# A change to a kernel

A Trainium2 kernel in raw Bass. Each change is traced through the code before it is run; then its result is given, and at the end why.

## The inputs

From the reference program:

~~~python
kernel_name = 'mk_prb_d4_jaxref_r8_c8f0d7'
~~~

The reference program's inputs, by name, type and shape:

~~~text
L0_attn_hidden_states: float32 [4, 1024, 256]
L0_attn_w_qkv: float32 [768, 256]
L0_attn_b_qkv: float32 [768]
L0_ffn_Wsh_up: float32 [2, 256, 128]
L0_ffn_Wsh_down: float32 [2, 128, 256]
L0_ffn_Wrt_up: float32 [16, 256, 128]
L0_ffn_Wrt_down: float32 [16, 128, 256]
L0_ffn_W_router: float32 [256, 16]
L1_attn_wq: float32 [256, 256]
L1_attn_wk: float32 [256, 256]
L1_attn_wv: float32 [256, 256]
L1_attn_wo: float32 [256, 256]
L1_attn_lq1: float32 [32]
L1_attn_lk1: float32 [32]
L1_attn_lq2: float32 [32]
L1_attn_lk2: float32 [32]
L1_ffn_gate_cp: float32 [2033]
L1_ffn_up_cp: float32 [2033]
L1_ffn_down_cp: float32 [2033]
L2_attn_norm1_w: float32 [256]
L2_attn_norm1_b: float32 [256]
L2_attn_norm2_w: float32 [256]
L2_attn_norm2_b: float32 [256]
L2_attn_time_decay: float32 [256]
L2_attn_time_faaaa: float32 [256]
L2_attn_Wr: float32 [256, 256]
L2_attn_Wk: float32 [256, 256]
L2_attn_Wv: float32 [256, 256]
L2_attn_Wo: float32 [256, 256]
L2_attn_time_mix_r: float32 [1, 1, 256]
L2_attn_time_mix_k: float32 [1, 1, 256]
L2_attn_time_mix_v: float32 [1, 1, 256]
L2_attn_Wcr: float32 [256, 256]
L2_attn_Wck: float32 [256, 768]
L2_attn_Wcv: float32 [768, 256]
L2_attn_cm_mix: float32 [1, 1, 256]
L2_ffn_w_gate_up: float32 [2048, 256]
L2_ffn_w_proj: float32 [256, 1024]
L3_attn_w_qkv: float32 [768, 256]
L3_attn_b_qkv: float32 [768]
L3_attn_w_out: float32 [256, 256]
L3_attn_b_out: float32 [256]
L3_ffn_gate_w: float32 [8, 256]
L3_ffn_w_up: float32 [704, 256]
L3_ffn_w_gate: float32 [704, 256]
L3_ffn_w_down: float32 [256, 704]
L3_ffn_up_A: float32 [8, 16, 256]
L3_ffn_up_B: float32 [8, 704, 16]
L3_ffn_gate_A: float32 [8, 16, 256]
L3_ffn_gate_B: float32 [8, 704, 16]
L3_ffn_down_A: float32 [8, 16, 704]
L3_ffn_down_B: float32 [8, 256, 16]
~~~

## The kernel

This version passes the check below. Parts that the changes do not touch are left out, as marked.

~~~python
import concourse.bass as bass
from concourse import mybir
from contextlib import ExitStack, contextmanager
import numpy as np
F32 = mybir.dt.float32
F16 = mybir.dt.float16
BF16 = mybir.dt.bfloat16
F32R = mybir.dt.float32r
U32 = mybir.dt.uint32
ALU = mybir.AluOpType
ACT = mybir.ActivationFunctionType
AX = mybir.AxisListType
RMAX = bass.bass_isa.ReduceOp.max
RADD = bass.bass_isa.ReduceOp.add
B, S, D = 4, 1024, 256
P = 128
H = P // 2
NT = S // P
KD = D // P
CH = 512
NC = S // CH
TC = CH // P
HD = 16
NM = 16
LN_EPS = 1e-5
RMS_EPS = 1.1920929e-07
# ... lines 27 to 32 stand in the diff
M3 = -(-H3 // P)
LAMBDA_INIT = 0.2
NSEG = 6
GROUP = 64
ARENA = 49584
QT = 256
# ... lines 39 to 44 stand in the diff
def stage(nc, *names, pool=False):
    with ExitStack() as ctx:
        sems = [ctx.enter_context(nc.semaphore(n)) for n in names]
        with nc.Block(no_gpsimd_drain=not pool) as block:
            yield (block, *sems)
        for s in sems:
            nc.sync.sem_clear(s)
        nc.all_engine_barrier(sem_only=True)
class Steps:
    def __init__(self, engine, sem):
        self.engine, self.sem, self.count = engine, sem, 0
    def __call__(self, instruction):
        self.count += 1
        instruction.then_inc(self.sem, 1)
        self.engine.wait_ge(self.sem, self.count)
# ... lines 60 to 64 left out
def tiles_of(dram):
    return dram.rearrange("b (t p) n -> p (b t) n", p=P)
def fetch_next(sp, m, src, batch):
    sp.sem_clear(m.x_in)
# ... lines 69 to 74 stand in the diff
        sp.dma_start(tiles_of(dst)[:, bass.ds(batch * NT + t, TC), :], m.acc[:, t:t + TC, :]).then_inc(m.stored[t // TC], 16)
class Arena:
    def __init__(self, tensor, start=0):
        self.tensor, self.at = tensor, start
    def take(self, *dims, dtype=F32):
        n = int(np.prod(dims))
        words = n if dtype in (F32, F32R, U32) else -(-n // 2)
        ap = self.tensor[:, self.at:self.at + words]
        self.at += words
        assert self.at <= self.tensor.shape[1], self.at
# ... lines 85 to 103 stand in the diff
                nonlocal n
                pool.affine_select(out=out, in_=out, compare_op=compare, fill=fill, base=base, pattern=pattern,
                                   channel_multiplier=channel_multiplier).then_inc(selected, 1)
                n += 1
                pool.wait_ge(selected, n)
# ... lines 109 to 116 left out
            for last in (H - 1, P - 1):
                place(m.mask_row[:, 1, H:P], ALU.not_equal, 0.0, -last, [[0, H]])
                place(m.mask_row[:, 1, 0:H], ALU.not_equal, 1.0, -last, [[0, H]])
# ... lines 120 to 125 stand in the diff
            dve.wait_ge(selected, 1)
            dve.tensor_copy(m.ident_h[:, :], m.ident[:, :])
            dve.tensor_copy(m.ident_b[:, :], m.ident[:, :])
        @block.sync
        def _(sp):
            sp.dma_start(m.x[:, :, :], rows(io.x[0])).then_inc(m.x_in, 16)
            for c in range(NC):
                sp.dma_start(m.sums[B, c * CH:(c + 1) * CH, :], io.x[B, c * CH:(c + 1) * CH, :]).then_inc(m.stored[c], 16)
            n = 0
            for i, (cos, sin) in enumerate(((io.cos0, io.sin0), (io.cos3, io.sin3))):
# ... lines 136 to 141 stand in the diff
        @block.sync
        def _(sp):
            for i in range(0, len(early), 2):
                sp.dma_start(*early[i]).then_inc(early_in[i] if isinstance(early_in, list) else early_in, 16)
            if fetch is not None:
                sp.wait_ge(m.x_in, 16)
                sp.sem_clear(m.x_in)
                sp.dma_start(m.x[:, :, :], rows(fetch[0])).then_inc(m.x_in, 16)
            for dst, src in late[0::2]:
                sp.dma_start(dst, src).then_inc(late_in, 16)
        @block.scalar
        def _(act):
            for i in range(1, len(early), 2):
                act.dma_start(*early[i]).then_inc(early_in[i] if isinstance(early_in, list) else early_in, 16)
            for dst, src in late[1::2]:
                act.dma_start(dst, src).then_inc(late_in, 16)
class Normalisation:
    SEMAPHORES = ("src_in", "stats", "std_in", "std_done", "rstd_in", "normed", "tile_turned", "pair_stored")
    def __init__(self, m, src, dst, dst_t, sems, fetched=False, bias=None, scale_w=None, scale_b=None, after=None):
        self.m, self.src, self.dst, self.dst_t, self.fetched, self.bias = m, src, dst, dst_t, fetched, bias
        self.scale_w, self.scale_b = scale_w, scale_b
        self.after = after
        self.bank = 4 if after is None else 0
# ... lines 165 to 170 left out
    def vector(self, dve, weights=None):
# ... lines 172 to 193 left out
    def tensor(self, pe):
        for t in range(NT):
            pe.wait_ge(self.normed, t + 1)
            for k in range(KD):
                at = (2 * k + t % 2) * P
                last = pe.transpose(self.m.ps[:, self.bank + t // 2, at:at + P], self.dst[:, t, k * P:(k + 1) * P],
                                    self.m.ident[:, :])
            last.then_inc(self.turned, 1)
# ... lines 202 to 226 left out
        def _(dve):
            norm.vector(dve)
        @block.tensor
        def _(pe):
            norm.tensor(pe)
        @block.scalar
        def _(act):
            norm.scalar(act)
# ... lines 235 to 238 left out
        first = Normalisation(m, m.acc, f.xn, m.xn_t, sems[:n], fetched=True)
# ... lines 240 to 242 left out
        def _(dve):
            first.vector(dve)
            second.vector(dve)
        @block.tensor
        def _(pe):
            first.tensor(pe)
            second.tensor(pe)
        @block.scalar
        def _(act):
            first.scalar(act)
            second.scalar(act)
        @block.gpsimd
        def _(pool):
            pool.memset(f.h_t[:, :, 0:1], 0.0)
# ... lines 257 to 264 left out
    half = HD // 2
# ... lines 266 to 405 left out
class MaximumPass:
    SEMAPHORES = ("score_pair_in", "score_pair_out", "max_steps", "max_split", "max_rows_set_0", "max_rows_set_1")
    def __init__(self, m, a, sems):
        self.m, self.a, self.maps = m, a, 4
        self.pair_in, self.pair_out, self.steps, self.split_done, *self.rows_set = sems
        self.step_count = 0
        self.items, self.done = [], {}
# ... lines 413 to 423 left out
        self.banks, self.share = [], {}
    def share_out(self, slots, group):
        total = 0.0
        for key, number, banks in slots:
# ... lines 428 to 435 left out
    def tensor_item(self, pe, n):
# ... lines 437 to 441 left out
        before = [i for i in range(n) if self.banks[i] == self.banks[n]]
# ... lines 443 to 450 left out
        _, g, j, qt, c = self.items[n]
# ... lines 452 to 454 left out
        if diag:
            for i in range(2):
                for odd in range(2):
                    half = slice(H * odd, H * odd + H)
                    pe.matmul(out[:, odd, w - P + H * i:w - P + H * i + H], m.mask_row[half, i, :],
                              m.mask_col[half, i, half], start=(i == 0), stop=False, skip_group_check=True)
        for odd in range(2):
            half = slice(H * odd, H * odd + H)
# ... lines 463 to 465 left out
    def step(self, dve, instruction):
        self.step_count += 1
        instruction.then_inc(self.steps, 1)
        dve.wait_ge(self.steps, self.step_count)
    def tensor_share(self, pe, key):
        for n in self.share.get(key, ()):
            self.tensor_item(pe, n)
    def vector_share(self, dve, key):
        for n in self.share.get(key, ()):
            self.vector_item(dve, n)
    def vector_start(self, dve):
        self.step(dve, dve.memset(self.a.mp[:, :, :, :], NEG))
    def vector_item(self, dve, n):
        a, out = self.a, self.pair_banks(n)
        dve.wait_ge(self.pair_in, n + 1)
        if self.items[n][0] == "turn":
            g = self.items[n][1]
            if g >= 2:
                dve.wait_ge(self.rows_set[g % 2], 16 * self.maps * (g // 2))
# ... lines 485 to 487 left out
        _, g, j, qt, c = self.items[n]
        w = min(CH, (qt + 1) * P - c * CH)
        dve.reduce_max(a.mp[:, 2 * j:2 * j + 2, qt, c], out[:, :, 0:w], AX.X).then_inc(self.pair_out, 1)
        if n in self.done:
            dve.wait_ge(self.pair_out, n + 1)
            mt = a.mt[:, g % 2, :, :].rearrange("p t (h s) -> p h t s", s=2)
# ... lines 494 to 511 stand in the diff
    units = [(c, g, kt) for c in range(NC) for g in range(groups) for kt in range(TC * (c + 1))]
    n_units = len(units)
    last_of = [max(n for n, u in enumerate(units) if u[:2] == (c, g)) for c in range(NC) for g in range(groups)]
# ... lines 515 to 527 left out
    def on_diagonal(n):
        return units[n][2] // TC == units[n][0]
    def first_query(n):
        c, g, kt = units[n]
# ... lines 532 to 539 stand in the diff
                fetch_next(sp, m, fetch, batch)
            if store is not None:
                store_sums(sp, m, store, batch, added)
        @block.tensor
        def _(pe):
            def score(v):
# ... lines 546 to 549 left out
                if v >= 2:
                    pe.wait_ge(exped, v - 1)
                for odd in range(2):
                    half = slice(H * odd, H * odd + H)
# ... lines 554 to 573 left out
            def turn(t, half):
# ... lines 575 to 636 left out
        def _(dve):
            step = Steps(dve, steps)
            keep = m.tri[:, :].unsqueeze(1).broadcast_to([P, 2, P])
            def add(t):
                dve.wait_ge(projected, t + 1)
                dve.scalar_tensor_tensor(m.acc[:, t, :], m.ps[:, project_bank(t), D:2 * D], out_scale, m.acc[:, t, :],
                                         ALU.mult, ALU.add).then_inc(added, 1)
# ... lines 644 to 648 left out
            def give(t, half):
# ... lines 650 to 654 left out
                sums = m.ps[:, turn_bank(u), :].rearrange("p (h c) -> p h c", c=width)
# ... lines 656 to 667 left out
                else:
# ... lines 669 to 678 left out
                    dve.tensor_tensor(y, y, a.z[:, half, :], ALU.subtract).then_inc(given, 1)
# ... lines 680 to 685 left out
                    add(t)
            def keep_sums(unit):
                dve.wait_ge(summed, last_of[unit] + 1)
# ... lines 689 to 695 stand in the diff
                    if on_diagonal(n):
                        dve.wait_ge(exped, v + 1)
                        diag = a.p[:, v % ring, :, q0:q0 + P]
# ... lines 699 to 707 left out
def attention_memory(m, ar, heads, vd, groups, ring):
# ... lines 709 to 718 left out
        a.mp = ar.take(4, NT, 2)
# ... lines 720 to 722 left out
    base = ar.at
# ... lines 724 to 732 left out
    a.xn = pre.take(NT, D)
# ... lines 734 to 738 left out
    ar = Arena(data)
    f.inter = ar.take(3, CH)
    f.gate = ar.take(2, CH)
    ar = Arena(parts)
# ... lines 743 to 745 left out
def gated_ffn(nc, m, f, wg, wu, wd, rms, batch, store):
    ni = F1 // P
    units = NC * ni
    with stage(nc, "x_high", "x_low", "upped", "silued", "gated", "high", "low", "square_even", "square_odd", "summed",
# ... lines 750 to 759 left out
        def _(sp):
            store_sums(sp, m, store, batch, added)
# ... lines 762 to 894 left out
        if rms:
            @block.gpsimd
            def _(pool):
                for n in range(units):
# ... lines 899 to 908 left out
                        pool.wait_ge(square_odd, n // 2 + 1)
                    if i >= 1:
                        if i >= 2:
# ... lines 912 to 933 stand in the diff
        if part == 0:
            self.step = Steps(dve, self.steps)
            lg = m.ps[:, 1, 0:NT * E_RT].rearrange("p (t e) -> p t e", e=E_RT)
            dve.wait_ge(self.logits, 1)
            self.step(dve.reduce_max(mx, lg, AX.X))
            dve.tensor_tensor(f.prob[:, :, :], lg, spread(), ALU.subtract).then_inc(self.shifted, 1)
        step = self.step
        if part == 1:
            dve.wait_ge(self.exped, 1)
# ... lines 943 to 945 left out
            for t in range(NT):
                dve.max(f.top[:, t, :], f.prob[:, t, :]).then_inc(self.steps, 1)
            step.count += NT
        if part == 2:
            dve.wait_ge(self.steps, step.count)
            for t in range(NT):
                dve.max_index(f.idx[:, t, :], f.top[:, t, :], f.prob[:, t, :]).then_inc(self.steps, 1)
            step.count += NT
# ... lines 954 to 1050 stand in the diff
               pool=True) as \
            (block, windows_in, basis_in_0, basis_in_1, formed, steps, turned, stored, split):
        basis_in = (basis_in_0, basis_in_1)
        basis_gu = io.basis.rearrange("s (t p) n -> t p s n", p=P)
        basis_d = io.basis.rearrange("s (h p c) n -> h c p s n", p=P, c=4)
        tiles = [("gu", t) for t in range(nt)] + [("d", t) for t in range(nt)]
        units = []
        for n, (kind, t) in enumerate(tiles):
# ... lines 1059 to 1065 left out
        def _(sp):
            for i, win in enumerate((io.win_gate, io.win_up)):
                sp.dma_start(f.win[:, i, :, :], rows(win)).then_inc(windows_in, 16)
            for h in range(KD):
                sp.dma_start(f.win[:, 2, 4 * h:4 * h + 4, :],
                             io.win_down.rearrange("(h p c) s -> h p c s", p=P, c=4)[h]).then_inc(windows_in, 16)
# ... lines 1072 to 1103 left out
        def _(act):
            for i, (n, win, out) in enumerate(units):
                act.wait_ge(turned, i + 1)
                turned_w = m.ps[:, i % 2, 0:D].rearrange("p (k n) -> p k n", k=KD)
                if i >= 2:
                    act.wait_ge(split, i - 1)
                act.activation(out[0], turned_w, ACT.Copy).then_inc(stored, 1)
                act.activation(f.whole[:, i % 2, :, :], turned_w, ACT.Copy).then_inc(stored, 1)
        @block.gpsimd
        def _(pool):
            for i, (n, win, out) in enumerate(units):
                pool.wait_ge(stored, 2 * (i + 1))
                pool.tensor_tensor(out[1], f.whole[:, i % 2, :, :], out[0].bitcast(F32), ALU.subtract).then_inc(split, 1)
# ... lines 1117 to 1120 left out
        def _(sp):
            for i, src in enumerate((io.lq1, io.lk1, io.lq2, io.lk2)):
                sp.dma_start(f.lqk[:, i, :], src.partition_broadcast(P)).then_inc(lam_in, 16)
# ... lines 1124 to 1134 left out
        def _(act):
            act.wait_ge(dots, 1)
            act.activation(m.small[:, 2:4], m.small[:, 0:2], ACT.Exp).then_inc(exped, 1)
# ... lines 1138 to 1187 left out
        def _(act):
            for u in range(len(outs)):
                act.wait_ge(turned, u + 1)
                act.activation(outs[u], m.ps[:, u % 4, :].bitcast(BF16)[:, 0:4 * P].rearrange("p (i n) -> p i n", n=P),
                               ACT.Copy).then_inc(stored, 1)
# ... lines 1193 to 1195 left out
        def _(dve):
            dve.wait_ge(*weights)
            dve.tensor_scalar(w.omix[:, :, :], w.mix[:, :, :], -1.0, 1.0, ALU.mult, ALU.add)
        @block.scalar
        def _(act):
            act.wait_ge(*weights)
            act.activation(w.decay[:, :], w.td[:, :], ACT.Exp).then_inc(steps, 1)
            act.wait_ge(steps, 1)
            act.activation(w.decay[:, :], w.decay[:, :], ACT.Exp, scale=-1.0)
            act.activation(w.bonus[:, :], w.tf[:, :], ACT.Exp)
# ... lines 1206 to 1218 left out
        def _(sp):
            fetch_next(sp, m, fetch, batch)
# ... lines 1221 to 1364 left out
        def _(pool):
            pool.wait_ge(maxes, 1)
            pool.partition_all_reduce(f.red_all[:, 0:2], f.red[:, 0:2], P, RMAX).then_inc(maxes_all, 1)
            pool.wait_ge(sums, 1)
            pool.partition_all_reduce(f.red_all[:, 2:4], f.red[:, 2:4], P, RADD).then_inc(sums_all, 1)
# ... lines 1370 to 1404 left out
        units = NQ * M3
        tiles = QT // P
        slots = []
# ... lines 1408 to 1411 left out
        mp = MaximumPass(m, a, max_sems)
# ... lines 1413 to 1440 left out
                        mp.tensor_share(pe, ("first", n))
# ... lines 1442 to 1476 left out
                        mp.tensor_share(pe, ("down", q))
# ... lines 1478 to 1534 left out
            def add(q):
                mp.vector_share(dve, ("down", q))
                dve.wait_ge(downed, q + 1)
                for j in range(tiles):
                    t = q * tiles + j
                    dve.tensor_tensor(m.acc[:, t, :], m.acc[:, t, :], m.ps[:, 3, j * D:(j + 1) * D],
                                      ALU.add).then_inc(added, 1)
# ... lines 1542 to 1571 left out
        def _(sp):
            fetch_next(sp, m, fetch, batch)
            mp.sync_rows(sp)
def program(nc, io, out):
    with ExitStack() as ctx:
        def sb(name, shape, dt=F32):
            return ctx.enter_context(nc.sbuf_tensor(name, shape, dt))
        m = Memory()
        m.ps = ctx.enter_context(nc.psum_tensor("ps", [P, 8, CH], F32))
        m.x = sb("x_next", [P, NT, D])
        m.sums = nc.dram_tensor("sums", (B + 1, S, D), F32, kind="Internal").ap()
        m.x_in = ctx.enter_context(nc.semaphore("next_in"))
        m.stored = [ctx.enter_context(nc.semaphore(f"sums_stored_{c}")) for c in range(NC)]
        m.ident = sb("ident", [P, P])
        m.ident_h = sb("ident_h", [P, P], F16)
        m.ident_b = sb("ident_b", [P, P], BF16)
        m.mask_row = sb("mask_row", [P, 2, P], BF16)
# ... lines 1589 to 1594 stand in the diff
        m.sin = sb("sin", [P, 2, NT, HD])
# ... lines 1596 to 1602 stand in the diff
        early_done, late_done = 0, 0
        @contextmanager
        def place(name, words, dt=F32):
            with nc.sbuf_tensor(name, [P, words], dt) as tensor:
                yield tensor
        def start(arena):
            ar = Arena(arena)
            m.acc = ar.take(NT, D)
            m.xn_t = ar.take(KD, S)
            return ar
        with place("arena0", ARENA) as arena:
# ... lines 1614 to 1643 stand in the diff
            ar = start(arena)
            wqkv = ar.take(KD, 3 * D)
            wo = ar.take(KD, D)
            turn = (ar.take(2 * NM * HD), ar.take(2 * NM * HD))
# ... lines 1648 to 1675 left out
        rest = ARENA - fixed - split
        with place("arena2", fixed) as arena, place("weights2", split, F32R) as parts:
# ... lines 1678 to 1688 left out
            late = [(w.wr, rows(io.wr2)), (w.wk, rows(io.wk2)), (w.wv, rows(io.wv2)), (w.wo, rows(io.wo2)),
# ... lines 1690 to 1791 left out
            def _(sp):
                for chunk_stored in m.stored:
                    sp.wait_ge(chunk_stored, 16)
# ... lines 1795 to 1814 left out
def lay_out(v):
    v = {k: np.asarray(x) for k, x in v.items()}
    t = np.ascontiguousarray
    x = v["L0_attn_hidden_states"]
    o = {"x": np.concatenate([x, np.zeros_like(x[:1])])}
    h = np.arange(NM)[:, None] * 3 * HD + np.arange(HD)[None, :]
# ... lines 1821 to 1828 stand in the diff
    o["cos3"], o["sin3"] = rotation_tables(1.0, S)
    for n in "qkvo":
        o[f"w{n}1"] = t(v[f"L1_attn_w{n}"].T)
# ... lines 1832 to 1838 left out
    for n, key in (("mix_r", "time_mix_r"), ("mix_k", "time_mix_k"), ("mix_v", "time_mix_v"), ("mix_c", "cm_mix"),
                   ("td", "time_decay"), ("tf", "time_faaaa"), ("n1w", "norm1_w"), ("n1b", "norm1_b"),
                   ("n2w", "norm2_w"), ("n2b", "norm2_b")):
# ... lines 1842 to 1865 left out
def kernel(**inputs):
# ... lines 1867 to 1870 left out
    io = Memory()
    io.__dict__.update({n: nc.dram_tensor(n, a.shape, mybir.dt.from_np(a.dtype), kind="ExternalInput").ap()
# ... lines 1873 to 1877 left out
~~~

## The check

Each version is built for the chip and then run in the instruction-level simulator with its race detector on. The run must end, and the outputs must be finite and agree with the reference within bounds. A version can fail by a data race, a semaphore race, a deadlock, NaN or inf, wrong values, a read of memory that it has not written, or a refusal by the build. The simulator fills memory that was never written with NaN and refuses most reads of bytes that still belong to an earlier tile.

## Change 1, to the kernel above

~~~diff
--- before.py
+++ after.py
@@ -27,6 +27,8 @@
 NEG = -1.0e30
 KEEP = 3.0e38
 E_SH, E_RT, F0 = 2, 16, 128
+SLOT_TILES = 2 * NT + E_RT
+EXPERT = 2 * KD * F0
 F1 = 1024
 F2 = 768
 H3, E3, R3 = 704, 8, 16
@@ -39,6 +41,9 @@
 NQ = S // QT
 MIXED = M3 + 4
 M_ROW = 48
+LEAD = 2
+COMBINED = 15
+WAITING = 20
 class Memory:
     pass
 @contextmanager
@@ -69,6 +74,9 @@
     for chunk_stored in m.stored:
         sp.sem_clear(chunk_stored)
     sp.dma_start(m.x[:, :, :], tiles_of(src)[:, bass.ds(batch * NT + NT, NT), :]).then_inc(m.x_in, 16)
+def forget(pool, done):
+    pool.dma_reset(range(done.num, done.num + 1))
+    pool.sem_clear(done)
 def store_sums(sp, m, dst, batch, added):
     for t in range(0, NT, TC):
         sp.wait_ge(added, t + TC)
@@ -85,19 +93,28 @@
         return view(ap if dtype == ap.dtype else ap.bitcast(dtype), *dims)
 def rows(dram, p=P):
     return dram.rearrange("(k p) n -> p k n", p=p)
-def setup_constants(nc, m, io):
-    with stage(nc, "cleared", "selected", "psum_cleared", "tables_in", pool=True) as (block, cleared, selected, psum_cleared, tables_in):
+def setup_constants(nc, m, f, io):
+    with stage(nc, "cleared", "selected", "psum_cleared", "tables_in", "zeroed", pool=True) as \
+            (block, cleared, selected, psum_cleared, tables_in, zeroed):
         @block.gpsimd
         def _(pool):
             pool.memset(m.ident[:, :], 0.0).then_inc(cleared, 1)
             pool.memset(m.mask_row[:, :, :], 0.0).then_inc(cleared, 1)
             pool.memset(m.mask_col[:, :, :], 0.0).then_inc(cleared, 1)
             pool.memset(m.tri[:, :], KEEP).then_inc(cleared, 1)
+            pool.memset(f.before[:, :], 1.0).then_inc(cleared, 1)
+            pool.memset(f.ones[:, :], 1.0)
+            pool.memset(f.zeros[:, :], 0.0).then_inc(zeroed, 1)
+            pool.iota(f.full_tiles[:, :, :], [[0, E_RT], [P, NT]], base=0, channel_multiplier=0,
+                      allow_small_or_imprecise_dtypes=True)
+            pool.iota(f.tile_number[:, :, :], [[1, SLOT_TILES], [0, E_RT]], base=0, channel_multiplier=0,
+                      allow_small_or_imprecise_dtypes=True)
             pool.memset(m.ones_col[:, :], 1.0)
+            pool.memset(m.ones_row[:, :], 1.0)
             pool.iota(m.iota16[:, :], [[1, 16]], base=0, channel_multiplier=0, allow_small_or_imprecise_dtypes=True)
             pool.iota(m.iota_x[:, :], [[1, E3], [0, R3]], base=0, channel_multiplier=0,
                       allow_small_or_imprecise_dtypes=True)
-            pool.wait_ge(cleared, 4)
+            pool.wait_ge(cleared, 5)
             pool.affine_select(out=m.ident[:, :], in_=m.ident[:, :], compare_op=ALU.not_equal, fill=1.0,
                                base=0, pattern=[[-1, P]], channel_multiplier=1).then_inc(selected, 1)
             def place(out, compare, fill, base, pattern, channel_multiplier=1):
@@ -120,6 +137,8 @@
                 place(m.mask_col[:, 1, :], ALU.not_equal, NEG, -last, [[0, P]])
             pool.affine_select(out=m.tri[:, :], in_=m.tri[:, :], compare_op=ALU.is_ge, fill=0.0,
                                base=0, pattern=[[1, P]], channel_multiplier=-1).then_inc(selected, 1)
+            pool.affine_select(out=f.before[:, :], in_=f.before[:, :], compare_op=ALU.is_ge, fill=0.0,
+                               base=-1, pattern=[[1, P]], channel_multiplier=-1).then_inc(selected, 1)
         @block.vector
         def _(dve):
             dve.memset(m.ps[:, :, :], 0.0).then_inc(psum_cleared, 1)
@@ -136,6 +155,9 @@
                 sp.dma_start(m.cos[:, i, :, :], rows(cos)).then_inc(tables_in, 16)
                 sp.dma_start(m.sin[:, i, :, :], rows(sin)).then_inc(tables_in, 16)
                 n += 2
+            sp.wait_ge(zeroed, 1)
+            sp.dma_start(m.slots_x.rearrange("(i p) d -> p i d", p=P),
+                         f.zeros[:, :].unsqueeze(1).broadcast_to([P, SLOT_TILES, D])).then_inc(m.slots_zeroed, 16)
             sp.wait_ge(tables_in, 16 * n)
 def load_weights(nc, m, early, early_in, late=(), late_in=None, fetch=None):
     with stage(nc) as (block,):
@@ -494,18 +516,23 @@
             self.step(dve, dve.tensor_reduce(a.mf[:, :, :], a.mp[:, :, :, :], AX.X, ALU.max, negate=True))
             self.step(dve, dve.tensor_copy(mt[:, :, :, 0], a.mf[:, :, :]))
             dve.tensor_tensor(mt[:, :, :, 1], a.mf[:, :, :], mt[:, :, :, 0], ALU.subtract).then_inc(self.split_done, 1)
-    def sync_rows(self, sp):
-        for n, item in enumerate(self.items):
-            if item[0] == "turn":
-                g = item[1]
+    def sync_share(self, sp, key):
+        for n in self.share.get(key, ()):
+            if self.items[n][0] == "turn":
+                g = self.items[n][1]
                 sp.wait_ge(self.pair_out, n + 1)
                 for h in range(self.maps):
                     r0 = M_ROW + 64 * (h % 2)
                     sp.dma_start(self.a.q[r0:r0 + 2, (g * self.maps + h) // 2, :],
                                  self.a.mrow[2 * h:2 * h + 2, g % 2, :]).then_inc(self.rows_set[g % 2], 16)
+    def sync_end(self, sp):
         for rows_set in self.rows_set:
             sp.wait_ge(rows_set, 16 * NM // 2)
-def attention(nc, m, a, maps, width, wout, out_scale, batch, fetch=None, store=None):
+    def sync_rows(self, sp):
+        for key in self.share:
+            self.sync_share(sp, key)
+        self.sync_end(sp)
+def attention(nc, m, a, maps, width, wout, out_scale, batch, fetch=None, store=None, routed=None):
     groups, pairs = NM // maps, maps // 2
     ring = a.p.shape[1]
     lag = 2
@@ -532,8 +559,20 @@
         return max(kt * P, c * CH) - c * CH
     diagonals = [sum(on_diagonal(i) for i in range(n)) for n in range(n_units + 1)]
     with stage(nc, "scored", "exped", "masked", "summed", "evac", "turned", "steps", "given", "y_turned", "y_stored",
-               "projected", "added") as \
+               "projected", "added", pool=routed is not None) as \
             (block, scored, exped, masked, summed, evac, turned, steps, given, y_turned, y_stored, projected, added):
+        if routed is not None:
+            @block.gpsimd
+            def _(pool):
+                forget(pool, m.scattered)
+                for made_stored in m.made_stored:
+                    pool.wait_ge(made_stored, 16 * SLOT_TILES // 8)
+                for t in range(NT):
+                    for r in range(2):
+                        pool.indirect_dma_start(routed.back[:, r, t, :], None, m.slots_y[:, :],
+                                                bass.IndirectOffsetOnAxis(routed.slot[:, r, t:t + 1], 0)
+                                                ).then_inc(m.combined_in, 16)
+                pool.wait_ge(m.combined_in, 16 * 2 * NT)
         @block.sync
         def _(sp):
             if fetch is not None:
@@ -689,7 +728,15 @@
                 if unit >= places:
                     dve.wait_ge(turned, halves * TC)
                 dve.tensor_copy(a.o[:, unit % places, :], m.ps[:, unit % 2, :]).then_inc(evac, 1)
+            def combine(t):
+                for r in range(2):
+                    step(dve.scalar_tensor_tensor(m.acc[:, t, :], routed.back[:, r, t, :], routed.top[:, t, r:r + 1],
+                                                  m.acc[:, t, :], ALU.mult, ALU.add))
             for block in range(n_blocks + lag):
+                if routed is not None and block == COMBINED:
+                    dve.wait_ge(m.combined_in, 16 * 2 * NT)
+                if routed is not None and 0 <= block - COMBINED < NT:
+                    combine(block - COMBINED)
                 for v in range(2 * block, 2 * block + 2) if block < n_blocks else ():
                     n = v // pairs
                     q0 = first_query(n)
@@ -912,22 +959,38 @@
                             pool.wait_ge(summed, adds(n - 1))
                         pool.tensor_tensor(f.acc[:, c, :], f.acc[:, c, :], f.sq[:, n % 2, :], ALU.add).then_inc(summed, 1)
 class Routing:
-    SEMAPHORES = ("logits", "route_steps", "shifted", "exped")
-    PARTS = 4
+    SEMAPHORES = ("logits", "route_steps", "shifted", "exped", "chosen", "ranked", "tiles_known", "placed")
+    PARTS = 5
     def __init__(self, m, f, w_router, sems):
         self.m, self.f, self.w_router = m, f, w_router
-        self.logits, self.steps, self.shifted, self.exped = sems
-    def tensor(self, pe):
+        (self.logits, self.steps, self.shifted, self.exped, self.chosen, self.ranked, self.tiles_known,
+         self.placed) = sems
+    def tensor_logits(self, pe):
         m = self.m
         for t in range(NT):
             for k in range(KD):
                 last = pe.matmul(m.ps[:, 1, t * E_RT:(t + 1) * E_RT], m.xn_t[:, k, t * P:(t + 1) * P],
                                  self.w_router[:, k, :], start=(k == 0), stop=(k == KD - 1))
         last.then_inc(self.logits, 1)
+    def tensor_ranks(self, pe, bank):
+        m, f = self.m, self.f
+        self.bank = bank
+        pe.wait_ge(self.chosen, 1)
+        flat = f.chosen[:, :, :].rearrange("p t e -> p (t e)")
+        pe.matmul(m.ps[:, bank, 0:NT * E_RT], f.before[:, :], flat, start=True, stop=False, skip_group_check=True)
+        for t in range(NT - 1):
+            later = NT - 1 - t
+            pe.matmul(m.ps[:, bank, (t + 1) * E_RT:NT * E_RT].rearrange("p (t e) -> p t e", e=E_RT), f.ones[:, :],
+                      f.chosen[:, t, :].unsqueeze(1).broadcast_to([P, later, E_RT]), start=False,
+                      stop=(t == NT - 2), skip_group_check=True)
+        for t in range(NT):
+            last = pe.matmul(m.ps[:, bank, NT * E_RT:(NT + 1) * E_RT], f.ones[:, :], f.chosen[:, t, :],
+                             start=(t == 0), stop=(t == NT - 1), skip_group_check=True)
+        last.then_inc(self.ranked, 1)
     def scalar(self, act):
         act.wait_ge(self.shifted, 1)
         act.activation(self.f.prob[:, :, :], self.f.prob[:, :, :], ACT.Exp).then_inc(self.exped, 1)
-    def vector(self, dve, part):
+    def vector(self, dve, part, bank=None):
         m, f = self.m, self.f
         mx = m.small[:, 0:NT]
         spread = lambda: mx.unsqueeze(2).broadcast_to([P, NT, E_RT])
@@ -954,97 +1017,232 @@
             dve.wait_ge(self.steps, step.count)
             step(dve.tensor_copy(f.idxf[:, :, :], f.idx[:, :, :]))
         if part == 3:
-            for t in range(NT):
-                for r, out in enumerate((f.gate_w, f.prob)):
-                    dve.tensor_scalar(out[:, t, :], m.iota16[:, :], f.idxf[:, t, r:r + 1], f.top[:, t, r:r + 1],
-                                      ALU.is_equal, ALU.mult).then_inc(self.steps, 1)
-            step.count += 2 * NT
+            numbers = m.iota16[:, :].unsqueeze(1).broadcast_to([P, NT, E_RT])
+            for r in range(2):
+                dve.tensor_tensor(f.one_hot[:, r, :, :], numbers,
+                                  f.idxf[:, :, r:r + 1].broadcast_to([P, NT, E_RT]), ALU.is_equal).then_inc(self.steps, 1)
+            step.count += 2
             dve.wait_ge(self.steps, step.count)
-            step(dve.tensor_tensor(f.gate_w[:, :, :], f.gate_w[:, :, :], f.prob[:, :, :], ALU.add))
-def experts(nc, m, f, a, w_router, wup, wdown, weights, batch, fetch):
-    ne = E_SH + E_RT
-    units = NC * ne
+            dve.tensor_tensor(f.chosen[:, :, :], f.one_hot[:, 0, :, :], f.one_hot[:, 1, :, :],
+                              ALU.add).then_inc(self.chosen, 1)
+        if part == 4:
+            counts = m.ps[:, bank, NT * E_RT:(NT + 1) * E_RT]
+            ranks = m.ps[:, bank, 0:NT * E_RT].rearrange("p (t e) -> p t e", e=E_RT)
+            need, upto, first = (f.few[:, i, :] for i in range(3))
+            dve.wait_ge(self.ranked, 1)
+            step(dve.tensor_tensor(f.over[:, :, :], counts.unsqueeze(2).broadcast_to([P, E_RT, NT]),
+                                   f.full_tiles[:, :, :], ALU.is_gt))
+            step(dve.tensor_reduce(need, f.over[:, :, :], AX.X, ALU.add))
+            step(dve.tensor_tensor_scan(upto, m.ones_row[:, 0:E_RT], need, 0.0, ALU.mult, ALU.add))
+            step(dve.tensor_tensor(first, upto, need, ALU.subtract))
+            step(dve.scalar_tensor_tensor(f.place[:, :, :], first.unsqueeze(1).broadcast_to([P, NT, E_RT]), float(P),
+                                          ranks, ALU.mult, ALU.add))
+            for r in range(2):
+                dve.tensor_tensor(f.one_hot[:, r, :, :], f.one_hot[:, r, :, :], f.place[:, :, :],
+                                  ALU.mult).then_inc(self.steps, 1)
+            step.count += 2
+            dve.wait_ge(self.steps, step.count)
+            step(dve.tensor_reduce(f.pos[:, :, :], f.one_hot[:, :, :, :], AX.X, ALU.add))
+            dve.tensor_copy(f.slot[:, :, :], f.pos[:, :, :]).then_inc(self.placed, 1)
+            step(dve.tensor_tensor(f.ended[:, :, :], f.tile_number[:, :, :],
+                                   upto.unsqueeze(1).broadcast_to([P, SLOT_TILES, E_RT]), ALU.is_ge))
+            step(dve.tensor_reduce(f.tile_of[:, :], f.ended[:, :, :], AX.X, ALU.add))
+            step(dve.tensor_scalar(f.tile_of[:, :], f.tile_of[:, :], float(E_RT - 1), float(E_SH), ALU.min, ALU.add))
+            dve.tensor_copy(f.tile_weights[:, :], f.tile_of[:, :]).then_inc(self.tiles_known, 1)
+def experts(nc, m, f, a, w_router, w_all, w_dram, weights, batch, fetch):
+    pairs = SLOT_TILES // 2
+    groups = pairs // 2
     n_max = len(MaximumPass.SEMAPHORES)
-    with stage(nc, "upped", "gelued", "downed", "added", *MaximumPass.SEMAPHORES, *Routing.SEMAPHORES) as \
-            (block, upped, gelued, downed, added, *sems):
+    with stage(nc, "upped", "gelued", "downed", "added", "slots_in_0", "slots_in_1", "slots_in_2",
+               "slots_in_3", "weights_in_0", "weights_in_1", "weights_in_2", "weights_in_3", "turned", "turn_kept", "tile_upped", "tile_gelued", "tile_downed", "kept",
+               *MaximumPass.SEMAPHORES, *Routing.SEMAPHORES, pool=True) as \
+            (block, upped, gelued, downed, added, slots_in_0, slots_in_1, slots_in_2, slots_in_3,
+             weights_in_0, weights_in_1, weights_in_2, weights_in_3, turned,
+             turn_kept, tile_upped, tile_gelued, tile_downed, kept, *sems):
+        weights_in = (weights_in_0, weights_in_1, weights_in_2, weights_in_3)
+        slots_in = (slots_in_0, slots_in_1, slots_in_2, slots_in_3)
         mp = MaximumPass(m, a, sems[:n_max])
         routing = Routing(m, f, w_router, sems[n_max:])
-        lightly = Routing.PARTS
-        per_step = len(mp.items) / (units - lightly)
-        mp.share_out([((n, i), per_step / 2, (4, 6)) for n in range(lightly, units) for i in range(2)], 2)
-        def product(n, j):
+        ahead = [(("route", i), LEAD, (4, 6)) for i in range(Routing.PARTS)] + [(("scatter",), WAITING, (4, 6))]
+        rest = len(mp.items) - LEAD * Routing.PARTS - WAITING
+        mp.share_out(ahead + [(("tiles", i), rest / (pairs + 2), (4, 6)) for i in range(pairs + 2)], 2)
+        def product(j):
             return m.ps[:, 2 + j // 2, (j % 2) * D:(j % 2 + 1) * D]
+        def slots_of(dram, g):
+            return dram[g * 4 * P:(g + 1) * 4 * P, :].rearrange("(i p) d -> p i d", p=P)
         @block.tensor
         def _(pe):
-            def down(n, j):
-                c, e = divmod(n, ne)
-                if j == 0:
-                    pe.wait_ge(gelued, n + 1)
-                u = n * TC + j
-                if j % 2 == 0 and n >= 1:
-                    pe.wait_ge(added, u - TC + 2)
-                last = pe.matmul(product(n, j), f.mid[:, n % 3, j * P:(j + 1) * P], wdown[:, e, :],
-                                 start=True, stop=True)
-                if j % 2 == 1:
+            def up(c, e):
+                if c >= 1:
+                    pe.wait_ge(gelued, E_SH * (c - 1) + e + 1)
+                elif e == 1:
+                    pe.wait_ge(routing.shifted, 1)
+                for k in range(KD):
+                    last = pe.matmul(m.ps[:, e, :], w_all[:, e * EXPERT + k * F0:e * EXPERT + (k + 1) * F0],
+                                     m.xn_t[:, k, c * CH:(c + 1) * CH], start=(k == 0), stop=(k == KD - 1))
+                last.then_inc(upped, 1)
+            def down(c):
+                pe.wait_ge(gelued, E_SH * (c + 1))
+                for j in range(TC):
+                    if j % 2 == 0 and c >= 1:
+                        pe.wait_ge(added, TC * (c - 1) + j + 2)
+                    for e in range(E_SH):
+                        last = pe.matmul(product(j), f.mid[:, E_SH * c + e, j * P:(j + 1) * P],
+                                         w_all[:, e * EXPERT + KD * F0:(e + 1) * EXPERT], start=(e == 0),
+                                         stop=(e == E_SH - 1))
                     last.then_inc(downed, 1)
-            routing.tensor(pe)
+            def tile_turn(i):
+                g = i // 2
+                pe.wait_ge(slots_in[g % 4], 16 * (g // 4 + 1))
+                if i >= 1:
+                    pe.wait_ge(turn_kept, i)
+                for half in range(2):
+                    for k in range(KD):
+                        last = pe.transpose(m.ps[:, 0, (2 * k + half) * P:(2 * k + half + 1) * P],
+                                            f.slots[:, g % 4, 2 * (i % 2) + half, k * P:(k + 1) * P], m.ident[:, :])
+                last.then_inc(turned, 1)
+            def tile_up_products(i):
+                pe.wait_ge(weights_in[i % 4], 32 * (i // 4 + 1))
+                pe.wait_ge(turn_kept, i + 1)
+                if i >= 1:
+                    pe.wait_ge(tile_gelued, i)
+                for half in range(2):
+                    for k in range(KD):
+                        last = pe.matmul(m.ps[:, 1, half * P:(half + 1) * P], f.w_tile[:, i % 4, half, k * F0:(k + 1) * F0],
+                                         f.slots_t[:, i % 2, k, half * P:(half + 1) * P], start=(k == 0),
+                                         stop=(k == KD - 1))
+                last.then_inc(tile_upped, 1)
+            def tile_down(i):
+                pe.wait_ge(tile_gelued, i + 1)
+                if i >= 2:
+                    pe.wait_ge(kept, i - 1)
+                for half in range(2):
+                    last = pe.matmul(m.ps[:, 2 + i % 2, half * D:(half + 1) * D], f.tile_mid[:, i % 2, half * P:(half + 1) * P],
+                                     f.w_tile[:, i % 4, half, KD * F0:EXPERT], start=True, stop=True)
+                last.then_inc(tile_downed, 1)
+            routing.tensor_logits(pe)
             pe.wait_ge(*weights)
-            for n in range(units + 1):
-                if n < units:
-                    c, e = divmod(n, ne)
-                    if n == 1:
-                        pe.wait_ge(routing.shifted, 1)
-                    if n >= 2:
-                        pe.wait_ge(gelued, n - 1)
-                    for k in range(KD):
-                        last = pe.matmul(m.ps[:, n % 2, :], wup[:, e, k, :], m.xn_t[:, k, c * CH:(c + 1) * CH],
-                                         start=(k == 0), stop=(k == KD - 1))
-                    last.then_inc(upped, 1)
-                    mp.tensor_share(pe, (n, 0))
-                for j in range(TC):
-                    if j == TC // 2:
-                        mp.tensor_share(pe, (n, 1))
-                    if n >= 1:
-                        down(n - 1, j)
+            up(0, 0)
+            mp.tensor_share(pe, ("route", 0))
+            up(0, 1)
+            mp.tensor_share(pe, ("route", 1))
+            up(1, 0)
+            up(1, 1)
+            down(0)
+            mp.tensor_share(pe, ("route", 2))
+            down(1)
+            mp.tensor_share(pe, ("route", 3))
+            routing.tensor_ranks(pe, 0)
+            mp.tensor_share(pe, ("route", 4))
+            mp.tensor_share(pe, ("scatter",))
+            pe.wait_ge(added, NT)
+            for i in range(pairs + 2):
+                if i < pairs:
+                    tile_turn(i)
+                if 1 <= i <= pairs:
+                    tile_up_products(i - 1)
+                mp.tensor_share(pe, ("tiles", i))
+                if i >= 2:
+                    tile_down(i - 2)
         @block.scalar
         def _(act):
-            for n in range(units):
-                act.wait_ge(upped, n + 1)
-                if n >= 3:
-                    act.wait_ge(downed, TC // 2 * (n - 2))
-                act.activation(f.mid[:, n % 3, :], m.ps[:, n % 2, :], ACT.Gelu).then_inc(gelued, 1)
-                if n == 0:
-                    routing.scalar(act)
+            def gelu(c, e):
+                act.wait_ge(upped, E_SH * c + e + 1)
+                act.activation(f.mid[:, E_SH * c + e, :], m.ps[:, e, :], ACT.Gelu).then_inc(gelued, 1)
+            gelu(0, 0)
+            routing.scalar(act)
+            gelu(0, 1)
+            gelu(1, 0)
+            gelu(1, 1)
+            for i in range(pairs + 2):
+                if i < pairs:
+                    act.wait_ge(turned, i + 1)
+                    if i >= 2:
+                        act.wait_ge(tile_upped, i - 1)
+                    act.activation(f.slots_t[:, i % 2, :, :], m.ps[:, 0, :].rearrange("p (k n) -> p k n", k=KD),
+                                   ACT.Copy).then_inc(turn_kept, 1)
+                if 1 <= i <= pairs:
+                    act.wait_ge(tile_upped, i)
+                    if i >= 3:
+                        act.wait_ge(tile_downed, i - 2)
+                    act.activation(f.tile_mid[:, (i - 1) % 2, :], m.ps[:, 1, 0:2 * P],
+                                   ACT.Gelu).then_inc(tile_gelued, 1)
+                if i >= 2:
+                    n = i - 2
+                    g = n // 2
+                    act.wait_ge(tile_downed, n + 1)
+                    if g >= 2 and n % 2 == 0:
+                        act.wait_ge(m.made_stored[g % 2], 16 * (g // 2))
+                    act.activation(f.made[:, g % 2, 2 * (n % 2):2 * (n % 2) + 2, :].rearrange("p i d -> p (i d)"),
+                                   m.ps[:, 2 + n % 2, :], ACT.Copy).then_inc(kept, 1)
         @block.vector
         def _(dve):
-            def add(n, j):
-                c, e = divmod(n, ne)
-                u = n * TC + j
-                t = c * TC + j
-                dve.wait_ge(downed, u // 2 + 1)
-                if e >= 1:
-                    dve.wait_ge(added, u - TC + 1)
-                out = product(n, j)
-                if e < E_SH:
-                    dve.tensor_tensor(m.acc[:, t, :], out, m.acc[:, t, :], ALU.add).then_inc(added, 1)
-                else:
-                    dve.scalar_tensor_tensor(m.acc[:, t, :], out, f.gate_w[:, t, e - E_SH:e - E_SH + 1],
-                                             m.acc[:, t, :], ALU.mult, ALU.add).then_inc(added, 1)
+            def add(c):
+                for j in range(TC):
+                    t = c * TC + j
+                    dve.wait_ge(downed, 2 * (t // 2) + 2)
+                    dve.tensor_tensor(m.acc[:, t, :], product(j), m.acc[:, t, :], ALU.add).then_inc(added, 1)
             mp.vector_start(dve)
             routing.vector(dve, 0)
-            for n in range(units + 1):
-                if 1 <= n < Routing.PARTS:
-                    routing.vector(dve, n)
-                mp.vector_share(dve, (n, 0))
-                for j in range(TC):
-                    if j == TC // 2:
-                        mp.vector_share(dve, (n, 1))
-                    if n >= 1:
-                        add(n - 1, j)
+            mp.vector_share(dve, ("route", 0))
+            routing.vector(dve, 1)
+            mp.vector_share(dve, ("route", 1))
+            routing.vector(dve, 2)
+            add(0)
+            mp.vector_share(dve, ("route", 2))
+            routing.vector(dve, 3)
+            add(1)
+            mp.vector_share(dve, ("route", 3))
+            routing.vector(dve, 4, 0)
+            mp.vector_share(dve, ("route", 4))
+            mp.vector_share(dve, ("scatter",))
+            for i in range(pairs + 2):
+                mp.vector_share(dve, ("tiles", i))
+        @block.gpsimd
+        def _(pool):
+            forget(pool, m.combined_in)
+            pool.wait_ge(m.slots_zeroed, 16)
+            pool.wait_ge(routing.placed, 1)
+            for r in range(2):
+                for t in range(NT):
+                    pool.indirect_dma_start(m.slots_x[:, :], bass.IndirectOffsetOnAxis(f.slot[:, r, t:t + 1], 0),
+                                            a.xn[:, t, :], None).then_inc(m.scattered, 16)
+            pool.wait_ge(m.scattered, 16 * 2 * NT)
         @block.sync
         def _(sp):
+            def fetch_slots(g):
+                sp.dma_start(f.slots[:, g % 4, :, :], slots_of(m.slots_x, g)).then_inc(slots_in[g % 4], 16)
+            def fetch_weights(i):
+                for half in range(2):
+                    e = sp.value_load(f.tile_weights[0:1, 2 * i + half:2 * i + half + 1], min_val=E_SH,
+                                      max_val=E_SH + E_RT - 1)
+                    sp.dma_start(f.w_tile[:, i % 4, half, :],
+                                 w_dram[bass.ds(e, 1), :, :].rearrange("a p n -> p (a n)")).then_inc(weights_in[i % 4], 16)
             fetch_next(sp, m, fetch, batch)
-            mp.sync_rows(sp)
+            for made_stored in m.made_stored:
+                sp.sem_clear(made_stored)
+            for part in range(Routing.PARTS):
+                mp.sync_share(sp, ("route", part))
+            sp.wait_ge(routing.tiles_known, 1)
+            for i in range(4):
+                fetch_weights(i)
+            mp.sync_share(sp, ("scatter",))
+            sp.wait_ge(m.scattered, 16 * 2 * NT)
+            for g in range(4):
+                fetch_slots(g)
+            for i in range(pairs + 2):
+                if i % 2 == 1 and i // 2 + 4 < groups:
+                    sp.wait_ge(turned, i + 1)
+                    fetch_slots(i // 2 + 4)
+                if i >= 2 and i + 2 < pairs:
+                    sp.wait_ge(tile_downed, i - 1)
+                    fetch_weights(i + 2)
+                mp.sync_share(sp, ("tiles", i))
+                if i >= 3 and i % 2 == 1:
+                    g = (i - 2) // 2
+                    sp.wait_ge(kept, 2 * (g + 1))
+                    sp.dma_start(slots_of(m.slots_y, g), f.made[:, g % 2, :, :]).then_inc(m.made_stored[g % 2], 16)
+            mp.sync_end(sp)
 def spline_weights(nc, m, f, io, wg, wu, wd):
     nt = F1 // P
     with stage(nc, "windows_in", "basis_in_0", "basis_in_1", "formed", "steps", "turned", "stored", "split",
@@ -1589,6 +1787,7 @@
         m.mask_col = sb("mask_col", [P, 2, P], BF16)
         m.tri = sb("tri", [P, P], BF16)
         m.ones_col = sb("ones_col", [P, 1])
+        m.ones_row = sb("ones_row", [P, E_RT])
         m.iota16 = sb("iota16", [P, E_RT])
         m.iota_x = sb("iota_x", [P, P])
         m.cos = sb("cos", [P, 2, NT, HD])
@@ -1596,7 +1795,12 @@
         m.small = sb("small", [P, 8 * NM])
         m.norm = sb("norm", [P, 2, 11 * NT])
         m.lam = sb("lam", [P, 1])
-        setup_constants(nc, m, io)
+        m.slots_x = nc.dram_tensor("slots_x", (SLOT_TILES * P, D), F32, kind="Internal").ap()
+        m.slots_y = nc.dram_tensor("slots_y", (SLOT_TILES * P, D), F32, kind="Internal").ap()
+        m.slots_zeroed = ctx.enter_context(nc.semaphore("slots_zeroed"))
+        m.made_stored = [ctx.enter_context(nc.semaphore(f"made_stored_{i}")) for i in range(2)]
+        m.scattered = ctx.enter_context(nc.semaphore("scattered"))
+        m.combined_in = ctx.enter_context(nc.semaphore("combined_in"))
         late_in = ctx.enter_context(nc.semaphore("late_in"))
         early_in = ctx.enter_context(nc.semaphore("early_in"))
         raw_in = [ctx.enter_context(nc.semaphore(f"raw_in_{i}")) for i in range(3)]
@@ -1614,30 +1818,51 @@
             ar = start(arena)
             wqkv = ar.take(KD, 3 * D)
             bqkv = ar.take(3 * D)
-            wup = ar.take(E_SH + E_RT, KD, F0)
-            wdown = ar.take(E_SH + E_RT, D)
+            f = Memory()
+            w_all = ar.take(E_SH * EXPERT)
+            f.w_tile = ar.take(4, 2, EXPERT)
             wroute = ar.take(KD, E_RT)
+            f.before = ar.take(P, dtype=BF16)
+            f.ones = ar.take(P, dtype=BF16)
+            f.full_tiles = ar.take(E_RT, NT)
+            f.tile_number = ar.take(SLOT_TILES, E_RT)
+            f.top = ar.take(NT, 8)
+            f.slot = ar.take(2, NT, dtype=U32)
+            f.back = ar.take(2, NT, D)
+            f.made = ar.take(2, 4, D)
+            f.zeros = f.back[:, 0, 0, :]
+            xn = ar.take(NT, D)
+            setup_constants(nc, m, f, io)
             early = [(wqkv, rows(io.w_qkv0)), (bqkv, io.b_qkv0.partition_broadcast(P)), (wroute, rows(io.w_router0))]
-            late = [*[(wup[:, :, k, :], io.w_up0[:, k * P:(k + 1) * P, :].rearrange("e p n -> p e n"))
-                      for k in range(KD)],
-                    (wdown, io.w_down0.rearrange("e p n -> p e n"))]
+            late = [(w_all.rearrange("p (e n) -> p e n", n=EXPERT), io.w_experts0[0:E_SH].rearrange("e p n -> p e n"))]
             load_weights(nc, m, early, early_in, late, late_in)
             early_done += 16 * len(early)
             late_done += 16 * len(late)
-            base = ar.at
             a = attention_memory(m, ar, NM, HD, NM // 4, 8)
-            f = Memory()
+            a.xn = xn
             ar = Arena(arena, a.free)
             f.prob = ar.take(NT, E_RT)
-            f.gate_w = ar.take(NT, E_RT)
-            f.top = ar.take(NT, 8)
             f.idx = ar.take(NT, 8, dtype=U32)
             f.idxf = ar.take(NT, 8)
-            f.mid = ar.take(3, CH)
+            f.one_hot = ar.take(2, NT, E_RT)
+            f.chosen = ar.take(NT, E_RT, dtype=BF16)
+            f.few = ar.take(3, E_RT)
+            f.over = ar.take(E_RT, NT)
+            f.place = ar.take(NT, E_RT)
+            f.pos = ar.take(2, NT)
+            f.ended = ar.take(SLOT_TILES, E_RT)
+            f.tile_of = ar.take(SLOT_TILES)
+            f.tile_weights = ar.take(SLOT_TILES, dtype=U32)
+            at = ar.at
+            f.mid = ar.take(E_SH * NC, CH)
+            ar = Arena(arena, at)
+            f.slots = ar.take(4, 4, D)
+            f.slots_t = ar.take(2, KD, 2 * P)
+            f.tile_mid = ar.take(2, 2 * P)
             with nc.Fori(0, B) as b:
                 attention_operands(nc, m, a, None, wqkv, bqkv, 0, False, NM, HD, (early_in, early_done))
-                experts(nc, m, f, a, wroute, wup, wdown, (late_in, late_done), b, io.x)
-                attention(nc, m, a, 4, 32, None, 1.0, b, store=m.sums)
+                experts(nc, m, f, a, wroute, w_all, io.w_experts0, (late_in, late_done), b, io.x)
+                attention(nc, m, a, 4, 32, None, 1.0, b, store=m.sums, routed=f)
         fixed, split = 2 * NT * D + 3 * KD * D + KD * D + 4 * NM * HD, 6 * KD * F1
         rest = ARENA - fixed - split
         with place("arena1", fixed) as arena, place("weight_parts1", split, F32R) as parts:
@@ -1821,8 +2046,9 @@
     order = np.concatenate([(h + j * HD).ravel() for j in range(3)])
     o["w_qkv0"] = t(v["L0_attn_w_qkv"][order].T)
     o["b_qkv0"] = t(v["L0_attn_b_qkv"][order])
-    o["w_up0"] = np.concatenate([v["L0_ffn_Wsh_up"], v["L0_ffn_Wrt_up"]])
-    o["w_down0"] = np.concatenate([v["L0_ffn_Wsh_down"], v["L0_ffn_Wrt_down"]])
+    ups = np.concatenate([v["L0_ffn_Wsh_up"], v["L0_ffn_Wrt_up"]]).reshape(E_SH + E_RT, KD, P, F0)
+    downs = np.concatenate([v["L0_ffn_Wsh_down"], v["L0_ffn_Wrt_down"]])
+    o["w_experts0"] = np.concatenate([ups[:, 0], ups[:, 1], downs], axis=2)
     o["w_router0"] = v["L0_ffn_W_router"]
     o["cos0"], o["sin0"] = rotation_tables(1.0, S)
     o["cos1"], o["sin1"] = (np.tile(np.repeat(x, 2, axis=0).ravel(), 2) for x in rotation_tables(-1.0, NM // 2))
~~~

### Trace

1. Hunks in order.
 - Constants: `SLOT_TILES` = 2*8+16 = 32, `EXPERT` = 512, `LEAD`, `COMBINED`, `WAITING`.
 - `forget` resets and clears a Pool DMA semaphore.
 - `setup_constants`: new `f.before`, `f.ones`, `f.zeros`, two iotas, `m.ones_row`, and a DMA that zeroes `m.slots_x`.
 - `MaximumPass`: `sync_rows` is split into `sync_share` and `sync_end`.
 - `attention`: Pool gathers into `routed.back`, and DVE runs `combine(t)` at blocks 15 to 22.
 - `Routing`: five parts, ranks in PSUM bank 0, slots and tile numbers.
 - `experts`: two shared experts, then 16 pairs of tiles. Banks 0 to 3 serve the products and 4 to 7 the maxima.
 - `program` and `lay_out`: new DRAM tensors, semaphores, arena layout and joined weights.

2. Setup. `cleared` is raised by ident, mask_row, mask_col, tri and before, so `wait_ge(cleared, 5)` matches. `affine_select` on `f.before` keeps 1 where -1 + j - p >= 0, that is p < j: strict ranks. `zeroed` precedes the DMA that reads `f.zeros`. That memory is `back[:, 0, 0, :]`; its next writer is the gather, long after `pool.wait_ge(m.slots_zeroed, 16)`. The remaining fills end before the stage barrier. Closed.

3. Ranks. The first matmul has `start=True` over columns 0..127. Seven more without start add tile t's totals to later tiles, the last over 112..127. Does the count group at 128..143, also with start, destroy the ranks? The Trainium skill's PSUM page says `first_mm` clears written-bits over the bank and not data; the rank group is already finished, so its data stay. The operands are bf16 ones and zeros, summed exactly in fp32.

4. Slots. `over` compares counts with 0,128,...,896, giving ceil(count/128), at most 8 tiles. The scan computes state*1 + need. `first*128 + rank` is unique per token and expert. The worst sum of ceilings fits 32 tiles, so slots stay below 4096. `tile_of` counts experts already ended, is capped at 15, and gains 2: range 2..17, matching `value_load`. Every DVE instruction here has at most one PSUM input. Dependent ones pass through `step` or a semaphore. Closed.

5. Weight layout. `ups[:, 0]`, `ups[:, 1]` and `downs` join to 128+128+256 = 512 columns. `k * F0` and `KD * F0:EXPERT` select the matching parts. `e` has size 1 in `"a p n -> p (a n)"`, so the result is [128, 512], the shape of `w_tile[:, i % 4, half, :]`.

6. Shared experts, engine by engine. PE: logits, up(0,0), share, up(0,1) after `shifted` (bank 1 has been read), share, up(1,0) after gelued 1, up(1,1) after gelued 2, down(0) after 2, down(1) after 4. For c=1, j=0 waits added 2 and j=2 waits added 4, so each bank is free. DVE waits downed 2,2,4,4,6,6,8,8, so no bank is read while PE writes it. DVE raises `chosen` in part 3, then does add(1) and share 3; PE does down(1), share 3, then ranks. No circular wait is visible.

7. Is bank 0 overwritten by `tile_turn(0)` while DVE still reads the ranks? `added` reaches 8 before part 4, so that wait does not guard it. The guard is `slots_in[0]`: SP fetches after `scattered`, Pool scatters after `placed`, and `placed` follows the stepped read of ranks. The chain closes it. The same chain covers `f.slots` overlapping `f.mid`, because `ranked` follows down(1) on PE and matmuls complete in order.

8. Tile loop at i=0, 8, 17. Turn 0 needs slots_in[0]>=16. Turn 8 is group 4 and needs 32; SP fetched group 4 at i=1 after turned 2, when group 0 was consumed. Two DMAs on one slot semaphore are therefore never in flight together. Weights: each fetch gives 32 by two halves and the wait is for the full 32*(i//4+1); pair i+2 is fetched after tile_downed i-1, when pair i-2 is done. At i=17 SP waits kept 16 and stores group 7.

9. Buffers. `slots_t` reuse waits tile_upped i-1, `tile_mid` reuse waits tile_downed i-2, bank 2+i%2 waits kept i-1, bank 0 waits turn_kept i, and bank 1 waits tile_gelued i. `made` group g waits store g-2. For ACT at n=4 that is SP's store at i=3, which needs kept 2, already given. Each `made_stored` gets four stores, 64 = 16*32//8. Closed.

10. Could the maximum pass block the loop? SP waits `tile_downed` i-1 before `sync_share(("tiles", i))`, and PE does `tensor_share` before that down. A jam needs turns of g and g-2 in one share. The `groups` count for layer 0 is 4, and a group's scores at 2 pairs x 12 spans make 24 items plus a turn, about 100 in all, so a tile share holds about four. Each `rows_set` gets 2 groups x 4 x 16 = 128, as `sync_end` expects. The rounding inside `share_out` is left out.

11. Scatter and gather. All 16 DMAs of each kind share one semaphore, and consumers wait the full 256, the only total that proves all have landed. The DMA page wants unique destination indices; step 4 gives that, across the 16 DMAs too. `slots_x` padding is zero or stale finite data, so no NaN reaches `made`. All 32 tiles of `slots_y` are written before the gather, since Pool waits both `made_stored`. `a.xn` is placed separately, so it outlives normalisation.

12. Clears. `combined_in` is cleared in experts after the previous attention stage ended, and `scattered` in attention after experts ended. SP clears `made_stored` before fetching weights, and ACT's waits on it come after `tile_downed`, which needs those weights. Ordered.

13. Does `combine` come before the acc tile is stored? Chunk 0 has 4 groups x 4 = 16 units, two steps each: v = 0..31, blocks 0..15. With `lag = 2` its last sums are kept around block 17. combine(0..3) runs at blocks 15..18, before the gives of that block. `added` reaching 4 needs turns and gives after that. Tiles 4..7 are combined by block 22, far before block 48. The exact give schedule is left out. `f.top`, `f.slot` and `f.back` sit before the attention memory, so they survive.

14. Space. The fixed part reaches 20592 words against 15648 before, 4944 more, of which 2048 is `xn`; scratch at `a.free` is 7104 words. `attention_memory` is left out, so the total cannot be formed. The 32 `value_load` calls on SP may need registers; nothing printed settles that.

15. No printed line fails. The riskiest access is `tile_turn(0)` writing bank 0, closed by the chain from `placed` through `scattered` to `slots_in`. Residual risks are arena space, registers, the give schedule against `COMBINED`, and how the race detector treats scatters into all of `slots_x`. The forecast is a pass.

Verdict before the run: it passes the check (chance of passing: 70 in 100).

### Result

The version passed the check. It also gave the right result on a Trainium2 chip.

## Why change 1 passed

A near version failed with a semaphore race:

~~~text
SemaphoreRace: Pool (I-2661) drains, which waits for semaphore $142 scattered to reach 512, the software DGE's count for the DMAs it queued on it, but the semaphore is at 256 after being decremented or cleared without a dma_reset: on hardware Pool is still waiting (dma_reset the semaphore before clearing it).
~~~

From that version to this one:

~~~diff
--- before.py
+++ after.py
@@ -75,4 +75,7 @@
         sp.sem_clear(chunk_stored)
     sp.dma_start(m.x[:, :, :], tiles_of(src)[:, bass.ds(batch * NT + NT, NT), :]).then_inc(m.x_in, 16)
+def forget(pool, done):
+    pool.dma_reset(range(done.num, done.num + 1))
+    pool.sem_clear(done)
 def store_sums(sp, m, dst, batch, added):
     for t in range(0, NT, TC):
@@ -562,4 +565,5 @@
             @block.gpsimd
             def _(pool):
+                forget(pool, m.scattered)
                 for made_stored in m.made_stored:
                     pool.wait_ge(made_stored, 16 * SLOT_TILES // 8)
@@ -569,4 +573,5 @@
                                                 bass.IndirectOffsetOnAxis(routed.slot[:, r, t:t + 1], 0)
                                                 ).then_inc(m.combined_in, 16)
+                pool.wait_ge(m.combined_in, 16 * 2 * NT)
         @block.sync
         def _(sp):
@@ -1049,8 +1054,8 @@
     groups = pairs // 2
     n_max = len(MaximumPass.SEMAPHORES)
-    with stage(nc, "upped", "gelued", "downed", "added", "scattered", "slots_in_0", "slots_in_1", "slots_in_2",
+    with stage(nc, "upped", "gelued", "downed", "added", "slots_in_0", "slots_in_1", "slots_in_2",
                "slots_in_3", "weights_in_0", "weights_in_1", "weights_in_2", "weights_in_3", "turned", "turn_kept", "tile_upped", "tile_gelued", "tile_downed", "kept",
                *MaximumPass.SEMAPHORES, *Routing.SEMAPHORES, pool=True) as \
-            (block, upped, gelued, downed, added, scattered, slots_in_0, slots_in_1, slots_in_2, slots_in_3,
+            (block, upped, gelued, downed, added, slots_in_0, slots_in_1, slots_in_2, slots_in_3,
              weights_in_0, weights_in_1, weights_in_2, weights_in_3, turned,
              turn_kept, tile_upped, tile_gelued, tile_downed, kept, *sems):
@@ -1196,4 +1201,5 @@
         @block.gpsimd
         def _(pool):
+            forget(pool, m.combined_in)
             pool.wait_ge(m.slots_zeroed, 16)
             pool.wait_ge(routing.placed, 1)
@@ -1201,5 +1207,6 @@
                 for t in range(NT):
                     pool.indirect_dma_start(m.slots_x[:, :], bass.IndirectOffsetOnAxis(f.slot[:, r, t:t + 1], 0),
-                                            a.xn[:, t, :], None).then_inc(scattered, 16)
+                                            a.xn[:, t, :], None).then_inc(m.scattered, 16)
+            pool.wait_ge(m.scattered, 16 * 2 * NT)
         @block.sync
         def _(sp):
@@ -1215,5 +1222,4 @@
             for made_stored in m.made_stored:
                 sp.sem_clear(made_stored)
-            sp.sem_clear(m.combined_in)
             for part in range(Routing.PARTS):
                 mp.sync_share(sp, ("route", part))
@@ -1222,5 +1228,5 @@
                 fetch_weights(i)
             mp.sync_share(sp, ("scatter",))
-            sp.wait_ge(scattered, 16 * 2 * NT)
+            sp.wait_ge(m.scattered, 16 * 2 * NT)
             for g in range(4):
                 fetch_slots(g)
@@ -1794,4 +1800,5 @@
         m.slots_zeroed = ctx.enter_context(nc.semaphore("slots_zeroed"))
         m.made_stored = [ctx.enter_context(nc.semaphore(f"made_stored_{i}")) for i in range(2)]
+        m.scattered = ctx.enter_context(nc.semaphore("scattered"))
         m.combined_in = ctx.enter_context(nc.semaphore("combined_in"))
         late_in = ctx.enter_context(nc.semaphore("late_in"))
~~~

The place most easily broken is the pair of semaphores that Pool's software-generated DMAs raise in every trip of `nc.Fori(0, B)`. Sixteen scatters raise `m.scattered` by 16 each, to 256, and sixteen gathers raise `m.combined_in` to 256; both must start again at zero in the next trip.

`forget` keeps this right: `pool.dma_reset(range(done.num, done.num + 1))` stands before `pool.sem_clear(done)`. The near version had `scattered` among the stage's names, so the stage's end cleared it with `nc.sync.sem_clear(s)` and no reset, and SP cleared `m.combined_in` the same way. Its message names `scattered`: the software DGE's count expects 512, two trips of 256, while the semaphore stands at 256. Pool's drain, which `pool=True` keeps, would wait for ever on hardware. The rule comes from the message.

The order of the clears also holds. Pool itself waits for 256 at the end of each block that issues the DMAs, and each `forget` runs in the other stage, past `all_engine_barrier`. SP's wait on `m.scattered` and DVE's on `m.combined_in` lie in the earlier stage, so no clear overtakes them.

The trace in hindsight. The forecast was right. Step 12 came nearest: it placed both clears in the opposite stage, but closed on order alone and never named `dma_reset`, which decided the near version. Step 1 had listed that `forget` "resets and clears".

Step 13 holds at "tiles 4..7 are combined by block 22, far before block 48". Chunk 0 has 16 units and chunk 1 has 4*8 = 32, so 48 units of two steps make 96 steps, and `range(2 * block, 2 * block + 2)` ends them at block 47. The number agrees, and blocks 15 to 22 hold all eight tiles.

Steps 10, 13 and 14 rested on left-out lines: `share_out`, the give schedule and the arena total. The pass settles those for the simulator, with the registers; the chip run gave the right result.

To carry over. Where a semaphore raised by Pool's software-generated DMAs is reused in a loop, check that each clear is preceded by a `dma_reset` of it, including the clear that a stage helper makes at its end.
